# A change to a kernel

A Trainium2 kernel in Tile for eight cores. Each change is traced through the code before it is run; then its result is given, and at the end why.

## The inputs

From the reference program:

~~~python
kernel_name = 'mk_adaln_d1_jaxref_r8_544310'
~~~

The reference program's inputs, by name, type and shape, before any split over the cores:

~~~text
L0_attn_hidden_states: bfloat16 [8, 512, 128]
L0_attn_ln1_g: bfloat16 [128]
L0_attn_ln1_b: bfloat16 [128]
L0_attn_ln2_g: bfloat16 [128]
L0_attn_ln2_b: bfloat16 [128]
L0_attn_q_U: bfloat16 [128, 16, 48]
L0_attn_q_V: bfloat16 [16, 48, 8]
L0_attn_q_b: bfloat16 [16, 8]
L0_attn_k_U: bfloat16 [128, 16, 48]
L0_attn_k_V: bfloat16 [16, 48, 8]
L0_attn_k_b: bfloat16 [16, 8]
L0_attn_v_U: bfloat16 [128, 16, 48]
L0_attn_v_V: bfloat16 [16, 48, 8]
L0_attn_v_b: bfloat16 [16, 8]
L0_attn_out_U: bfloat16 [128, 96]
L0_attn_out_V: bfloat16 [96, 128]
L0_attn_out_b: bfloat16 [128]
L0_attn_fc1_U: bfloat16 [128, 64]
L0_attn_fc1_V: bfloat16 [64, 512]
L0_attn_fc1_b: bfloat16 [512]
L0_attn_fc2_U: bfloat16 [512, 64]
L0_attn_fc2_V: bfloat16 [64, 128]
L0_attn_fc2_b: bfloat16 [128]
L0_ffn_norm_weight: bfloat16 [128]
L0_ffn_router_w: bfloat16 [8, 128]
L0_ffn_sw1: bfloat16 [128, 512]
L0_ffn_sb1: bfloat16 [512]
L0_ffn_sw2: bfloat16 [512, 128]
L0_ffn_sb2: bfloat16 [128]
L0_ffn_ew1: bfloat16 [8, 128, 512]
L0_ffn_eb1: bfloat16 [8, 512]
L0_ffn_ew2: bfloat16 [8, 512, 128]
L0_ffn_eb2: bfloat16 [8, 128]
L0_c: bfloat16 [8, 128]
L0_wmod: bfloat16 [128, 768]
~~~

## The kernel

This version passes the check below.

~~~python
import contextlib
from concourse import mybir, bass
F = mybir.dt.float32
B = mybir.dt.bfloat16
R = mybir.dt.float32r
I32 = mybir.dt.int32
A = mybir.ActivationFunctionType
OP = mybir.AluOpType
AX = mybir.AxisListType
CORES = ("core_a", "core_b", "hbm")
NEG = -1.0e30
P = 128
NT = 4
def input_shard_spec():
    return {
        "L0_attn_hidden_states": (CORES, None, None),
        "L0_c": (CORES, None),
    }
def kernel(tc, ins, outs):
    nc = tc.nc
    g = lambda n: ins["L0_" + n]
    with (
        tc.sbuf_pool(name="per", bufs=1) as per,
        tc.sbuf_pool(name="wk", bufs=2) as wk,
        contextlib.ExitStack() as stack,
    ):
        ps0 = tc.psum_pool(name="ps0", bufs=2)
        ps = ps0.__enter__()
        dma = [nc.sync, nc.scalar, nc.gpsimd]
        def T(shape, dt, name):
            return per.tile(shape, dt, name=name)
        ccol = T([P, 1], B, "ccol")
        nc.scalar.dma_start(out=ccol[:], in_=g("c").rearrange("a p -> p a"))
        wmod = T([P, 768], B, "wmod")
        nc.scalar.dma_start(out=wmod[:], in_=g("wmod")[:, :])
        nc.scalar.preload_act_table_set("natural_log_exp_and_others")
        x_bf = T([P, NT, P], B, "x_bf")
        nc.sync.dma_start(out=x_bf[:], in_=g("attn_hidden_states")[0].rearrange("(n p) d -> p n d", p=P))
        U = {}
        V = {}
        for w in "kqv":
            U[w] = T([P, 768], B, "U" + w)
            V[w] = T([P, 6, 8], B, "V" + w)
        ldU = lambda w, e: e.dma_start(out=U[w][:], in_=g("attn_%s_U" % w).rearrange("d h r -> d (h r)"))
        ldV = lambda w, e: e.dma_start(out=V[w][:], in_=g("attn_%s_V" % w).rearrange("h r e -> (h r) e").rearrange("(p j) e -> p j e", j=6))
        ldU("k", nc.sync)
        ldV("k", nc.sync)
        ldU("q", nc.sync)
        ldV("q", nc.sync)
        prmA = T([4, P], B, "prmA")
        for r0, nm in ((0, "attn_k_b"), (1, "attn_q_b")):
            nc.sync.dma_start(out=prmA[r0:r0 + 1, :], in_=g(nm)[:, :].rearrange("h e -> (h e)").rearrange("(a p) -> a p", p=P))
        nc.sync.dma_start(out=prmA[2:3, :], in_=g("attn_ln1_g").rearrange("(a p) -> a p", p=P))
        nc.sync.dma_start(out=prmA[3:4, :], in_=g("attn_ln1_b").rearrange("(a p) -> a p", p=P))
        ldU("v", nc.sync)
        ldV("v", nc.sync)
        outU = T([P, 96], B, "outU")
        nc.sync.dma_start(out=outU[:], in_=g("attn_out_U")[:, :])
        outV = T([96, P], B, "outV")
        nc.sync.dma_start(out=outV[:], in_=g("attn_out_V")[:, :])
        prm = T([64, P], B, "prm")
        r = 0
        rows = {}
        for nm, n in (("attn_v_b", 1), ("attn_ln2_g", 1), ("attn_ln2_b", 1), ("attn_fc1_b", 4), ("ffn_norm_weight", 1),
                      ("ffn_sb1", 4), ("ffn_eb1", 32), ("ffn_router_w", 8)):
            ap = g(nm)
            src = ap[:, :] if len(ap.shape) == 2 else ap
            if len(ap.shape) == 1:
                src = ap.rearrange("(a p) -> a p", p=P)
            elif nm == "ffn_eb1":
                src = ap.rearrange("e (c p) -> (e c) p", p=P)
            elif nm == "attn_v_b":
                src = ap[:, :].rearrange("h e -> (h e)").rearrange("(a p) -> a p", p=P)
            nc.sync.dma_start(out=prm[r:r + n, :], in_=src)
            rows[nm] = r
            r += n
        nrows = r
        brow = T([1, 2, P], B, "brow")
        nc.sync.dma_start(out=brow[:, 0, :], in_=g("attn_out_b").rearrange("(a p) -> a p", a=1))
        nc.sync.dma_start(out=brow[:, 1, :], in_=g("attn_fc2_b").rearrange("(a p) -> a p", a=1))
        f1U = T([P, 64], B, "f1U")
        nc.sync.dma_start(out=f1U[:], in_=g("attn_fc1_U")[:, :])
        f1V = T([64, 512], B, "f1V")
        nc.sync.dma_start(out=f1V[:], in_=g("attn_fc1_V")[:, :])
        f2U = T([P, 4, 64], B, "f2U")
        nc.sync.dma_start(out=f2U[:], in_=g("attn_fc2_U").rearrange("(c p) r -> p c r", p=P))
        f2V = T([64, P], B, "f2V")
        nc.sync.dma_start(out=f2V[:], in_=g("attn_fc2_V")[:, :])
        eb2 = T([9, P], B, "eb2")
        nc.sync.dma_start(out=eb2[0:8, :], in_=g("ffn_eb2")[:, :])
        nc.sync.dma_start(out=eb2[8:9, :], in_=g("ffn_sb2").rearrange("(a p) -> a p", a=1))
        w1 = T([P, 9, 512], B, "w1")
        w2 = T([P, 9, 4, P], B, "w2")
        onesb = T([P, P], B, "onesb")
        nc.vector.memset(onesb[:], 1.0)
        zer = T([P, 512], B, "zer")
        nc.vector.memset(zer[:], 0.0)
        ident = T([P, P], B, "ident")
        nc.gpsimd.affine_select(out=ident[:], in_=onesb[:], compare_op=OP.is_equal, fill=0.0, base=0,
                                pattern=[[-1, P]], channel_multiplier=1)
        hm0 = T([P, 16], B, "hm0")
        hmask = T([P, 16], B, "hmask")
        nc.gpsimd.affine_select(out=hm0[:], in_=onesb[:, 0:16], compare_op=OP.is_ge, fill=0.0, base=0,
                                pattern=[[-8, 16]], channel_multiplier=1)
        nc.gpsimd.affine_select(out=hmask[:], in_=hm0[:], compare_op=OP.is_ge, fill=0.0, base=7,
                                pattern=[[8, 16]], channel_multiplier=-1)
        mA = T([P, P], B, "mA")
        nc.gpsimd.affine_select(out=mA[:], in_=zer[:, 0:P], compare_op=OP.is_ge, fill=NEG, base=0,
                                pattern=[[-1, P]], channel_multiplier=1)
        epsc = T([P, 1], F, "epsc")
        nc.vector.memset(epsc[:], 1e-5)
        kmask = T([P, 4], F, "kmask")
        nc.vector.tensor_reduce(kmask[:], hmask[:].rearrange("p (j hh) -> p hh j", j=4), axis=AX.X, op=OP.add)
        identR = T([P, P], R, "identR")
        nc.vector.tensor_copy(identR[:], ident[:])
        Va = T([P, NT, 16, 9], B, "Va")
        comb = T([P, NT, 8], F, "comb")
        cbb = T([P, NT, 9], B, "cbb")
        nhalf = T([P, 4], F, "nhalf")
        st = {}
        def act_rsqrt(out, var, n, tag):
            lv = wk.tile([P, n], F, name="lv" + tag)
            nc.scalar.activation(lv[:], var, A.Ln, bias=epsc[:])
            st["exp"] = nc.scalar.activation(out, lv[:], A.Exp, scale=-0.5)
        def pool_rsqrt(out, var, eps, n, tag):
            v = wk.tile([P, n], F, name="prs" + tag)
            nc.gpsimd.tensor_scalar(v[:], var, eps, None, op0=OP.add)
            return nc.gpsimd.tensor_tensor(out, v[:], nhalf[:, 0:n], op=OP.pow)
        ca = wk.tile([P, 1], F, name="ca")
        nc.vector.scalar_tensor_tensor(ca[:], ccol[:], -1.0, ccol[:], op0=OP.mult, op1=OP.max)
        ce = wk.tile([P, 1], F, name="ce")
        nc.scalar.activation(ce[:], ca[:], A.Exp, scale=-1.0)
        cn = wk.tile([P, 1], F, name="cn")
        nc.vector.scalar_tensor_tensor(cn[:], ccol[:], 0.0, ce[:], op0=OP.is_ge, op1=OP.max)
        cd = wk.tile([P, 1], F, name="cd")
        nc.vector.tensor_scalar(cd[:], ce[:], 1.0, None, op0=OP.add)
        nc.vector.tensor_mul(cn[:], cn[:], ccol[:])
        nc.vector.reciprocal(cd[:], cd[:])
        nc.vector.tensor_mul(cn[:], cn[:], cd[:])
        csil = T([P, P], B, "csil")
        nc.vector.tensor_scalar(csil[:], onesb[:], cn[:], None, op0=OP.mult)
        mod = T([P, 6, P], F, "mod")
        warm_ps = ps.tile([P, 512], F, name="dmy", bufs=1)
        def warm(n):
            for _ in range(n):
                nc.tensor.matmul(warm_ps[:], lhsT=onesb[:], rhs=zer[:], start=True, stop=True)
        pe_pro = tc.manual_schedule(engines={mybir.EngineType.PE})
        pe_pro.__enter__()
        warm(5)
        ups = {}
        def fold_t(w):
            ups[w] = ps.tile([P, 768], B, name="ex")
            for j in range(6):
                nc.tensor.transpose(ups[w][:, j * P:(j + 1) * P], U[w][:].rearrange("d (p j) -> d j p", j=6)[:, j, :], ident[:])
        fold_t("k")
        mps = ps.tile([P, 512], F, name="acc")
        nc.tensor.matmul(mps[:, 0:256], lhsT=csil[:], rhs=wmod[:, 0:256], start=True, stop=True)
        fold_t("q")
        warm(3)
        scA = T([P, P], F, "scA")
        nc.vector.tensor_scalar(scA[:], mps[:, P:2 * P], 1.0, None, op0=OP.add)
        nc.scalar.copy(mod[:, 0, :], mps[:, 0:P])
        def stats(src_of, n, tag):
            st = wk.tile([P, n, 6], F, name="st" + tag)
            mv = wk.tile([P, n, 2], F, name="mv" + tag)
            for i in range(n):
                nc.vector.bn_stats(st[:, i, :], src_of(i))
            for i in range(n):
                nc.vector.bn_aggr(mv[:, i, :], st[:, i, :])
            return mv
        bc = lambda t, n=NT: t.unsqueeze(1).to_broadcast([P, n, P])
        mv = stats(lambda i: x_bf[:, i, :], NT, "x")
        rs = wk.tile([P, NT], F, name="rsx")
        act_rsqrt(rs[:], mv[:, :, 1], NT, "x")
        h = T([P, NT, P], F, "h")
        xn = T([P, NT, P], F, "xn")
        n1 = T([P, NT, P], R, "n1")
        for i in range(NT):
            nc.vector.scalar_tensor_tensor(xn[:, i, :], x_bf[:, i, :], mv[:, i, 0:1], scA[:], op0=OP.subtract, op1=OP.mult)
        for i in range(NT):
            nc.vector.scalar_tensor_tensor(h[:, i, :], xn[:, i, :], rs[:, i:i + 1], mod[:, 0, :], op0=OP.mult, op1=OP.add)
        mv = stats(lambda i: h[:, i, :], NT, "h")
        rs = wk.tile([P, NT], F, name="rsh")
        act_rsqrt(rs[:], mv[:, :, 1], NT, "h")
        nmr = wk.tile([P, NT], F, name="nmrh")
        nc.vector.scalar_tensor_tensor(nmr[:], mv[:, :, 0], -1.0, rs[:], op0=OP.mult, op1=OP.mult)
        for i in range(NT):
            if i % 2:
                nc.scalar.activation(n1[:, i, :], h[:, i, :], A.Identity, bias=nmr[:, i:i + 1], scale=rs[:, i:i + 1])
            else:
                nc.vector.tensor_scalar(n1[:, i, :], h[:, i, :], mv[:, i, 0:1], rs[:, i:i + 1], op0=OP.subtract, op1=OP.mult)
        ISQ = 1.0 / (8.0 ** 0.5)
        Wfv = T([P, P], R, "Wfv")
        vbd = {}
        Wf = {}
        for w in "kqv":
            vbd[w] = T([P, 6, 16, 8], B, "vbd" + w)
            nc.gpsimd.tensor_tensor(vbd[w][:], V[w][:].unsqueeze(2).to_broadcast([P, 6, 16, 8]),
                                    hmask[:].unsqueeze(1).unsqueeze(3).to_broadcast([P, 6, 16, 8]), op=OP.mult)
        nc.gpsimd.memset(Va[:, :, :, 8:9], 1.0)
        nc.gpsimd.memset(cbb[:], 1.0)
        nc.gpsimd.memset(nhalf[:], -0.5)
        def fold(w):
            vb = vbd[w]
            ut = T([P, 768], B, "ut" + w)
            nc.scalar.copy(ut[:], ups[w][:])
            wps = ps.tile([P, 512], F, name="mx")
            for j in range(6):
                nc.tensor.matmul(wps[:, 0:P], lhsT=ut[:, j * P:(j + 1) * P], rhs=vb[:, j, :, :].rearrange("p h e -> p (h e)"),
                                 start=(j == 0), stop=(j == 5))
            Wf[w] = Wfv if w == "v" else T([P, P], R, "Wf" + w)
            nc.scalar.activation(Wf[w][:], wps[:, 0:P], A.Copy, scale=ISQ if w == "q" else 1.0)
        fold("k")
        fold("q")
        cpa = ps.tile([P, 512], B, name="pv", bufs=1)
        nc.tensor.transpose(cpa[:, 0:4], prmA[:], ident[0:4, 0:4])
        colA = T([P, 4], F, "colA")
        nc.vector.tensor_copy(colA[:], cpa[:, 0:4])
        qbs = T([P, 1], F, "qbs")
        nc.vector.tensor_scalar(qbs[:], colA[:, 1:2], ISQ, None, op0=OP.mult)
        kbm = T([P, 4], F, "kbm")
        nc.vector.tensor_scalar(kbm[:], kmask[:], colA[:, 0:1], None, op0=OP.mult)
        warm(6)
        fold_t("v")
        x1T = T([P, 512], R, "x1T")
        xps = [ps.tile([P, 512], F, name="acc") for _ in range(2)]
        for i in (2, 3, 0, 1):
            nc.tensor.matmul(xps[i // 2][:, (i % 2) * P:(i % 2 + 1) * P], lhsT=n1[:, i, :], rhs=identR[:], start=True, stop=True)
        nc.vector.tensor_scalar(x1T[:, 256:512], xps[1][:, 0:256], colA[:, 2:3], colA[:, 3:4], op0=OP.mult, op1=OP.add)
        nc.scalar.activation(x1T[:, 0:256], xps[0][:, 0:256], A.Identity, bias=colA[:, 3:4], scale=colA[:, 2:3])
        warm(2)
        fold("v")
        warm(1)
        pe_pro.__exit__(None, None, None)
        ps0.__exit__(None, None, None)
        psA = stack.enter_context(tc.psum_pool(name="psA", bufs=1, reuse_waits="tile"))
        psB_cm = tc.psum_pool(name="psB", bufs=1, reuse_waits="tile")
        psB = psB_cm.__enter__()
        def ext(dt=F, w=512):
            return psA.tile([P, w], dt, name="oth", bufs=1)
        def sct():
            return psB.tile([P, 2, 512], F, name="sc", bufs=3)
        QT = T([P, 512], R, "QT")
        KT = T([P, 4, 512], R, "KT")
        kps = sct()
        nc.tensor.matmul(kps[:, 0, :], lhsT=Wf["k"][:], rhs=x1T[:], start=True, stop=True)
        qps = sct()
        nc.tensor.matmul(qps[:, 0, :], lhsT=Wf["q"][:], rhs=x1T[:], start=True, stop=True)
        nc.scalar.activation(KT[:, 0, :], kps[:, 0, :], A.Identity, bias=kbm[:, 0:1], scale=kmask[:, 0:1])
        nc.vector.tensor_scalar(QT[:, 256:512], qps[:, 0, 256:512], qbs[:], None, op0=OP.add)
        KF = T([P, 512], F, "KF")
        nc.vector.tensor_scalar(KF[:], kps[:, 0, :], colA[:, 0:1], None, op0=OP.add)
        for hh in range(1, 4):
            nc.gpsimd.tensor_scalar(KT[:, hh, :], KF[:], kmask[:, hh:hh + 1], None, op0=OP.mult)
        nc.gpsimd.dma_start(out=w1[:, 8, :], in_=g("ffn_sw1")[:, :])
        nc.gpsimd.dma_start(out=w2[:, 8, :, :], in_=g("ffn_sw2").rearrange("(c p) o -> p c o", p=P))
        for e2 in range(4):
            nc.gpsimd.dma_start(out=w1[:, 2 * e2:2 * e2 + 2, :], in_=g("ffn_ew1")[2 * e2:2 * e2 + 2].rearrange("e d h -> d e h"))
            nc.gpsimd.dma_start(out=w2[:, 2 * e2:2 * e2 + 2, :, :], in_=g("ffn_ew2")[2 * e2:2 * e2 + 2].rearrange("e (c p) o -> p e c o", p=P))
        nc.vector.tensor_scalar(QT[:, 0:256], qps[:, 0, 0:256], qbs[:], None, op0=OP.add)
        def make_v():
            vps = ext()
            for i in range(NT):
                nc.tensor.matmul(vps[:, i * P:(i + 1) * P], lhsT=x1T[:, i * P:(i + 1) * P], rhs=Wfv[:], start=True, stop=True)
            nc.vector.tensor_copy(Va[:, :, :, 0:8], vps[:].rearrange("p (n h e) -> p n h e", n=NT, h=16))
        col = T([P, 64], F, "col")
        rw = T([P, 8], B, "rw")
        C = lambda nm, k=0: col[:, rows[nm] + k:rows[nm] + k + 1]
        def columns():
            cps = ext(B, 1024)
            nc.tensor.transpose(cps[:, 0:nrows], prm[0:nrows, :], ident[0:nrows, 0:nrows])
            nc.vector.tensor_copy(col[:, 0:nrows], cps[:, 0:nrows])
            nc.gpsimd.tensor_copy(rw[:], col[:, rows["ffn_router_w"]:rows["ffn_router_w"] + 8])
            vbb = st["vbb"] = T([P, P], B, "vbb")
            nc.gpsimd.tensor_scalar(vbb[:], onesb[:], C("attn_v_b"), 1.0, op0=OP.mult, op1=OP.mult)
        ouT = T([96, P], B, "ouT")
        fT = T([64, 5, P], B, "fT")
        Wo = T([P, P], B, "Wo")
        F1 = T([P, 512], B, "F1")
        F2 = T([P, 4, P], B, "F2")
        brows = T([P, 2, P], F, "brows")
        hb = T([P, NT, P], F, "hb")
        def ffold1():
            tps = ext(B, 1024)
            nc.tensor.transpose(tps[0:96, 0:P], outU[:], ident[:])
            nc.tensor.transpose(tps[0:64, P:2 * P], f1U[:], ident[:])
            for cki in range(4):
                nc.tensor.transpose(tps[0:64, (2 + cki) * P:(3 + cki) * P], f2U[:, cki, :], ident[:])
            nc.vector.tensor_copy(ouT[:], tps[0:96, 0:P])
            nc.vector.tensor_copy(fT[:], tps[0:64, P:6 * P].rearrange("p (a b) -> p a b", b=P))
        def ffold2():
            wps = ext()
            nc.tensor.matmul(wps[:, 0:P], lhsT=ouT[:], rhs=outV[:], start=True, stop=True)
            nc.vector.tensor_copy(Wo[:], wps[:, 0:P])
        def ffold3():
            wps = ext()
            nc.tensor.matmul(wps[:], lhsT=fT[:, 0, :], rhs=f1V[:], start=True, stop=True)
            nc.vector.tensor_copy(F1[:], wps[:])
        def ffold4():
            wps = ext()
            for cki in range(4):
                nc.tensor.matmul(wps[:, cki * P:(cki + 1) * P], lhsT=fT[:, 1 + cki, :], rhs=f2V[:], start=True, stop=True)
            nc.vector.tensor_mul(F2[:], wps[:].rearrange("p (a b) -> p a b", b=P), bc(gate["a"][:]))
        scB = T([P, P], F, "scB")
        xg = T([P, NT, P], F, "xg")
        def scale_w2():
            for e in (8, 0, 1, 2, 3, 4, 5, 6, 7):
                nc.gpsimd.tensor_mul(w2[:, e, :, :], w2[:, e, :, :], bc(gate["b"][:]))
                if e == 8:
                    nc.gpsimd.tensor_mul(eb2[:], eb2[:], gate["b"][0:9, :])
        gate = {}
        def mod_rest():
            mp2 = ext()
            nc.tensor.matmul(mp2[:], lhsT=csil[:], rhs=wmod[:, 256:768], start=True, stop=True)
            nc.vector.tensor_copy(mod[:, 2:6, :], mp2[:].rearrange("p (a b) -> p a b", b=P))
            for nm, i in (("a", 2), ("b", 5)):
                s = T([P, P], F, "gs" + nm)
                nc.gpsimd.tensor_scalar(s[:], mod[:, i, :], 0.0, 2.0, op0=OP.is_ge, op1=OP.mult)
                nc.gpsimd.tensor_scalar(s[:], s[:], -1.0, 1.0, op0=OP.add, op1=OP.mult)
                gt = T([P, P], F, "gate" + nm)
                nc.gpsimd.tensor_mul(gt[:], s[:], mod[:, i, :])
                nc.gpsimd.tensor_scalar(gt[:], gt[:], 0.25, 1.0, op0=OP.max, op1=OP.mult)
                nc.gpsimd.tensor_mul(gt[:], gt[:], s[:])
                gate[nm] = gt
            nc.gpsimd.tensor_scalar(scB[:], mod[:, 4, :], 1.0, 1.0, op0=OP.add, op1=OP.mult)
        def ffold5():
            bps = ext()
            nc.tensor.matmul(bps[:, 0:P], lhsT=st["vbb"][:], rhs=Wo[:], start=True, stop=False, skip_group_check=True)
            nc.tensor.matmul(bps[:, 0:P], lhsT=onesb[0:1, :], rhs=brow[:, 0, :], start=False, stop=True, skip_group_check=True)
            nc.tensor.matmul(bps[:, P:2 * P], lhsT=onesb[0:1, :], rhs=brow[:, 1, :], start=True, stop=True, skip_group_check=True)
            nc.vector.tensor_copy(brows[:], bps[:, 0:2 * P].rearrange("p (a b) -> p a b", b=P))
            nc.gpsimd.tensor_add(hb[:], h[:], bc(brows[:, 0, :]))
            t = T([P, P], F, "gfb")
            nc.gpsimd.tensor_mul(t[:], gate["a"][:], brows[:, 1, :])
            nc.gpsimd.tensor_add(xg[:], x_bf[:], bc(t[:]))
        rj = lambda j: slice(32 * j, 32 * j + 32)
        units = [(3, jp, (hh,)) for hh in range(4) for jp in range(2)]
        units += [(2, jp, (hh,)) for hh in range(4) for jp in range(2)]
        units += [(1, jp, (2 * x, 2 * x + 1)) for x in range(2) for jp in range(2)]
        units += [(0, jp, (0, 1, 2, 3)) for jp in range(2)]
        pTs = {}
        pvt = {}
        def pvtile():
            st["pv"] = psA.tile([P, 512], F, name="pv", bufs=1)
            return st["pv"][:, 0:288].rearrange("p (a h e) -> p a h e", a=2, e=9)
        def warm2(n):
            if 0 in pvt:
                for _ in range(n):
                    nc.tensor.matmul(st["pv"][:, 288:512], lhsT=onesb[:], rhs=zer[:, 0:224], start=True, stop=True, skip_group_check=True)
        def front(u):
            s, jp, hhs = units[u]
            W = (s + 1) * P
            n = len(hhs)
            sc = sct()
            for k, hh in enumerate(hhs):
                for b in range(2):
                    j = 2 * jp + b
                    nc.tensor.matmul(sc[:, b, k * W:(k + 1) * W], lhsT=QT[rj(j), s * P:(s + 1) * P], rhs=KT[rj(j), hh, 0:W],
                                     start=(k == 0), stop=False, skip_group_check=True)
            for k in range(n):
                for b in range(2):
                    nc.tensor.matmul(sc[:, b, (k + 1) * W - P:(k + 1) * W], lhsT=ident[:], rhs=mA[:], start=False, stop=True, skip_group_check=True)
            small = n > 2
            nm = wk.tile([P, 2, n], B if small else F, name="nm%d" % n, bufs=4)
            nc.vector.tensor_reduce(nm[:], sc[:, :, 0:n * W].rearrange("p b (k w) -> p b k w", w=W), axis=AX.X, op=OP.max, negate=True)
            def finish():
                ex = wk.tile([P, 2, n, W], B, name="ex%d" % (n * W), bufs=4)
                if small:
                    for b in range(2):
                        nc.tensor.matmul(sc[:, b, :].rearrange("p (k w) -> p k w", w=W), lhsT=ident[:],
                                         rhs=nm[:, b, :].unsqueeze(2).to_broadcast([P, n, W]), start=False, stop=True, skip_group_check=True)
                    st["exp"] = nc.scalar.activation(ex[:].rearrange("p b n w -> p b (n w)"), sc[:], A.Exp)
                else:
                    for b in range(2):
                        for k in range(n):
                            st["exp"] = nc.scalar.activation(ex[:, b, k, :], sc[:, b, k * W:(k + 1) * W], A.Exp, bias=nm[:, b, k:k + 1])
                pT = wk.tile([P, 2, n, s + 1, P], B, name="pT%d" % (n * W), bufs=6)
                nc.sync.dma_start_transpose(out=pT[:].rearrange("p b n k q -> p (b n k) q"), in_=ex[:].rearrange("p b n w -> p (b n w)"))
                pTs[u] = pT
            return finish
        def back(u):
            s, jp, hhs = units[u]
            G = 0 if s >= 2 else 1
            if G not in pvt:
                pvt[G] = pvtile()
            pT = pTs.pop(u)
            for b in range(2):
                for k, hh in enumerate(hhs):
                    hd = 4 * (2 * jp + b) + hh
                    for kt in range(s + 1):
                        nc.tensor.matmul(pvt[G][:, s % 2, hd, :], lhsT=pT[:, b, k, kt, :], rhs=Va[:, kt, hd, :],
                                         start=(kt == 0), stop=(kt == s), skip_group_check=True)
        def normalise(G):
            ctx = T([P, 2, 16, 8], B, "ctx%d" % G)
            rd = wk.tile([P, 2, 16], F, name="rd")
            nc.vector.reciprocal(rd[:], pvt[G][:, :, :, 8])
            nc.vector.tensor_mul(ctx[:], pvt[G][:, :, :, 0:8], rd[:].unsqueeze(3).to_broadcast([P, 2, 16, 8]))
            return ctx
        G1, G2 = (2, 2), (0, 2)
        fillers = [None, make_v, None, mod_rest, None, columns, None, ffold1, None, ffold2, None, ffold3, None, ffold4, None, ffold5, scale_w2]
        xm = T([P, NT, P], F, "xm")
        x2T = T([P, 512], B, "x2T")
        nT = T([P, 512], B, "nT")
        cbT = T([9, 512], B, "cbT")
        nosync = mybir.DependencyInfo(mybir.DependencyClass.NoSync, mybir.DependencyReason.DATA)
        def mid(G, ctx, oth):
            t0, n = G
            N = n * P
            sl = slice(t0 * P, t0 * P + N)
            tg = slice(t0, t0 + n)
            v2 = lambda t: t.rearrange("p (a b) -> p a b", b=P)
            cp = oth(B, 1024)
            for o in range(n):
                nc.tensor.transpose(cp[:, o * P:(o + 1) * P], ctx[:, o, :, :].rearrange("p h e -> p (h e)"), ident[:])
            cT = wk.tile([P, N], B, name="cT")
            nc.vector.tensor_copy(cT[:], cp[:, 0:N])
            yield
            ap = oth()
            for o in range(n):
                nc.tensor.matmul(ap[:, o * P:(o + 1) * P], lhsT=cT[:, o * P:(o + 1) * P], rhs=Wo[:], start=True, stop=True)
            h2 = wk.tile([P, n, P], F, name="h2")
            nc.vector.tensor_add(h2[:], v2(ap[:, 0:N]), hb[:, tg, :])
            mv2 = stats(lambda o: h2[:, o, :], n, "m")
            rs2 = wk.tile([P, n], F, name="rs2")
            if t0 == 2:
                act_rsqrt(rs2[:], mv2[:, :, 1], n, "m")
                po = None
            else:
                po = pool_rsqrt(rs2[:], mv2[:, :, 1], 1e-5, n, "a")
            xh = wk.tile([P, n, P], F, name="xh")
            xi = nc.gpsimd.tensor_mul(xh[:], h2[:], bc(gate["a"][:], n))
            if po:
                tc.add_manual_dep(xi.ins, po.ins.name, nosync, reason="the root first")
            nc.gpsimd.tensor_add(xh[:], xh[:], xg[:, tg, :])
            yield
            n2 = wk.tile([P, n, P], B, name="n2")
            for o in range(n):
                nc.vector.tensor_scalar(n2[:, o, :], h2[:, o, :], mv2[:, o, 0:1], rs2[:, o:o + 1], op0=OP.subtract, op1=OP.mult)
            tp = oth(B, 1024)
            for o in range(n):
                nc.tensor.transpose(tp[:, o * P:(o + 1) * P], n2[:, o, :], ident[:])
            nc.vector.tensor_scalar(x2T[:, sl], tp[:, 0:N], C("attn_ln2_g"), C("attn_ln2_b"), op0=OP.mult, op1=OP.add)
            yield
            gl = wk.tile([P, 4, N], B, name="gl")
            for c2 in range(2):
                hp = psC.tile([P, 512], F, name="ha", bufs=2)
                for c in (2 * c2, 2 * c2 + 1):
                    o = (c % 2) * N
                    nc.tensor.matmul(hp[:, o:o + N], lhsT=F1[:, c * P:(c + 1) * P], rhs=x2T[:, sl], start=True, stop=True)
                for c in (2 * c2, 2 * c2 + 1):
                    o = (c % 2) * N
                    gi = nc.scalar.activation(gl[:, c, :], hp[:, o:o + N], A.Gelu_apprx_tanh, bias=C("attn_fc1_b", c))
                    tc.add_manual_dep(gi.ins, st["exp"].ins.name, nosync, reason="one table load")
            yield
            mp = oth()
            for c in range(4):
                for o in range(n):
                    nc.tensor.matmul(mp[:, o * P:(o + 1) * P], lhsT=gl[:, c, o * P:(o + 1) * P], rhs=F2[:, c, :], start=(c == 0 and o == 0), stop=(c == 3),
                                     skip_group_check=True)
            nc.vector.tensor_add(xm[:, tg, :], v2(mp[:, 0:N]), xh[:])
            mv3 = stats(lambda o: xm[:, t0 + o, :], n, "m")
            rs3 = wk.tile([P, n], F, name="rs3")
            pool_rsqrt(rs3[:], mv3[:, :, 1], 1e-5, n, "b")
            h3 = wk.tile([P, n, P], F, name="h3")
            for o in range(n):
                nc.vector.scalar_tensor_tensor(h3[:, o, :], xm[:, t0 + o, :], mv3[:, o, 0:1], scB[:], op0=OP.subtract, op1=OP.mult)
            yield
            for o in range(n):
                nc.vector.scalar_tensor_tensor(h3[:, o, :], h3[:, o, :], rs3[:, o:o + 1], mod[:, 3, :], op0=OP.mult, op1=OP.add)
            sq = wk.tile([P, P], F, name="sq")
            ms = wk.tile([P, n], F, name="ms")
            for o in range(n):
                nc.vector.tensor_tensor_reduce(sq[:], h3[:, o, :], h3[:, o, :], 1.0 / 128.0, 1e-8, OP.mult, OP.add, ms[:, o:o + 1])
            rr = wk.tile([P, n], F, name="rr")
            nc.gpsimd.tensor_tensor(rr[:], ms[:], nhalf[:, 0:n], op=OP.pow)
            yield
            nn = wk.tile([P, n, P], B, name="nn")
            for o in range(n):
                nc.vector.tensor_scalar(nn[:, o, :], h3[:, o, :], rr[:, o:o + 1], None, op0=OP.mult)
            tp = oth(B, 1024)
            for o in range(n):
                nc.tensor.transpose(tp[:, o * P:(o + 1) * P], nn[:, o, :], ident[:])
            nc.vector.tensor_scalar(nT[:, sl], tp[:, 0:N], C("ffn_norm_weight"), None, op0=OP.mult)
            yield
            lp = oth()
            for o in range(n):
                nc.tensor.matmul(lp[:, o * 8:o * 8 + 8], lhsT=nT[:, (t0 + o) * P:(t0 + o + 1) * P], rhs=rw[:], start=True, stop=True)
            pr = wk.tile([P, n, 8], F, name="pr")
            nc.scalar.activation(pr[:], lp[:, 0:n * 8].rearrange("p (a b) -> p a b", b=8), A.Tanh, scale=0.5)
            nc.vector.tensor_scalar(pr[:], pr[:], 0.5, 0.5, op0=OP.mult, op1=OP.add)
            m8 = wk.tile([P, n, 8], F, name="m8")
            pm = wk.tile([P, n, 8], F, name="pm")
            for o in range(n):
                nc.vector.max(m8[:, o, :], pr[:, o, :])
                nc.vector.scalar_tensor_tensor(pm[:, o, :], pr[:, o, :], m8[:, o, 1:2], pr[:, o, :], op0=OP.is_ge, op1=OP.mult)
            dn = wk.tile([P, n], F, name="dn")
            nc.vector.tensor_reduce(dn[:], pm[:], axis=AX.X, op=OP.add)
            nc.vector.tensor_scalar(dn[:], dn[:], 1e-6, None, op0=OP.add)
            nc.vector.reciprocal(dn[:], dn[:])
            nc.vector.tensor_mul(cbb[:, tg, 0:8], pm[:], dn[:].unsqueeze(2).to_broadcast([P, n, 8]))
            nc.vector.tensor_mul(comb[:, tg, :], pm[:], dn[:].unsqueeze(2).to_broadcast([P, n, 8]))
            yield
            tp = oth(B, 1024)
            for o in range(n):
                nc.tensor.transpose(tp[0:9, o * P:(o + 1) * P], cbb[:, t0 + o, :], ident[:])
            nc.vector.tensor_copy(cbT[:, sl], tp[0:9, 0:N])
            yield
        acc = T([P, NT, P], F, "moeacc")
        mine = T([P, NT, P], B, "mine")
        seen = set()
        def hidden(e, t0, n):
            N = n * P
            hs = wk.tile([P, 4, 512], B, name="hs", bufs=3)
            bias = lambda c: C("ffn_sb1", c) if e == 8 else C("ffn_eb1", e * 4 + c)
            per_bank = 512 // N
            def step(c0):
                if n == 4:
                    act = c0 != 1
                else:
                    act = c0 == 0 or e % 2 == 0
                hp = psC.tile([P, 512], F, name="ha" if act else "hd", bufs=2 if act else 1)
                for c in range(c0, c0 + per_bank):
                    o = (c - c0) * N
                    nc.tensor.matmul(hp[:, o:o + N], lhsT=w1[:, e, c * P:(c + 1) * P], rhs=nT[:, t0 * P:t0 * P + N], start=True, stop=True)
                for c in range(c0, c0 + per_bank):
                    o = (c - c0) * N
                    if act:
                        nc.scalar.activation(hs[:, c, 0:N], hp[:, o:o + N], A.Relu, bias=bias(c))
                    else:
                        nc.vector.tensor_scalar(hs[:, c, 0:N], hp[:, o:o + N], bias(c), 0.0, op0=OP.add, op1=OP.max)
            return hs, [lambda c0=c0: step(c0) for c0 in range(0, 4, per_bank)]
        def output(e, t0, n, hs, last=()):
            box = []
            def step(o):
                if not box:
                    box.append(psC.tile([P, 512], F, name="acc", bufs=3))
                op_ = box[0][:, o * P:(o + 1) * P]
                t = t0 + o
                for c in range(4):
                    nc.tensor.matmul(op_, lhsT=hs[:, c, o * P:(o + 1) * P], rhs=w2[:, e, c, :], start=(c == 0), stop=(c == 3 and e != 8))
                if e == 8:
                    nc.tensor.matmul(op_, lhsT=cbT[:, t * P:(t + 1) * P], rhs=eb2[:], start=False, stop=True)
                if o < n - 1:
                    return
                if e == 8:
                    sl = slice(t0, t0 + n)
                    nc.vector.tensor_add(acc[:, sl, :], box[0][:, 0:n * P].rearrange("p (a b) -> p a b", b=P), (acc if t0 in seen else xm)[:, sl, :])
                else:
                    for k in range(n):
                        t = t0 + k
                        nc.vector.scalar_tensor_tensor((mine if t in last else acc)[:, t, :], box[0][:, k * P:(k + 1) * P], comb[:, t, e:e + 1],
                                                       (acc if t in seen else xm)[:, t, :], op0=OP.mult, op1=OP.add)
                seen.update(range(t0, t0 + n))
            return [lambda o=o: step(o) for o in range(n)]
        def weave(a, b):
            steps = [((i + 0.5) / len(a), 0, f) for i, f in enumerate(a)] + [((i + 0.5) / len(b), 1, f) for i, f in enumerate(b)]
            for _, _, f in sorted(steps, key=lambda x: x[:2]):
                f()
        def warm3(n):
            if n:
                w = psC.tile([P, 512], F, name="hd", bufs=1)
                for _ in range(n):
                    nc.tensor.matmul(w[:], lhsT=onesb[:], rhs=zer[:], start=True, stop=True)
        with tc.manual_schedule(engines={mybir.EngineType.PE}):
            pend = {}
            backs = list(range(16))
            hook = {}
            for u in range(len(units) + 1):
                if u < len(units):
                    pend[u] = front(u)
                if u - 1 in pend:
                    pend.pop(u - 1)()
                want = u - 5 if u < 17 else {17: 14, 18: 16}.get(u, 16)
                while backs and backs[0] < want:
                    back(backs.pop(0))
                if u == 18:
                    ctx1 = normalise(0)
                    m1 = mid(G1, ctx1, ext)
                if u in (19, 20):
                    next(m1)
                f = fillers.pop(0) if fillers else None
                if f:
                    f()
        with tc.manual_schedule(engines={mybir.EngineType.PE, mybir.EngineType.DVE}):
            next(m1)
            psB_cm.__exit__(None, None, None)
            psC = stack.enter_context(tc.psum_pool(name="psC", bufs=2, reuse_waits="tile"))
            next(m1)
            for u in range(16, len(units) - 1):
                back(u)
            next(m1)
            back(len(units) - 1)
            ctx2 = normalise(1)
            m2 = mid(G2, ctx2, lambda dt=F, w=512: psA.tile([P, w], dt, name="pv", bufs=1))
            warm3(0)
            next(m1)
            next(m2)
            next(m1)
            next(m2)
            h0, s0 = hidden(0, 2, 2)
            weave(s0, [])
            next(m1)
            next(m2)
            next(m2)
            jobs = [(1, 2, 2), (2, 2, 2), (3, 2, 2), (8, 2, 2)] + [(e, 0, 4) for e in range(4, 8)] + [(e, 0, 2) for e in (8, 0, 1, 2, 3)]
            extra = {(2, 2, 2): [m2], (3, 2, 2): [m1, m2], (8, 2, 2): [m2], (4, 0, 4): [m2], (6, 0, 4): [m2]}
            cur = (0, 2, 2), h0
            for i, j in enumerate(jobs + [None]):
                for m in extra.get(j, ()):
                    next(m)
                hn, sn = hidden(*j) if j else (None, [])
                (e, t0, n), hc = cur
                last = (2, 3) if e == 7 else (0, 1) if j is None else ()
                weave(sn, output(e, t0, n, hc, last))
                cur = j, hn
        for G in (G1, G2):
            every = T([P, 8, 2 * P], B, "every%d" % G[0])
            with tc.collective(replica_groups=[list(range(8))], shared_outs=[every[:]], sems=1) as cc:
                (recv,) = cc.sems
                cc.remote_dma_broadcast_einops(every[:], mine[:, G[0]:G[0] + 2, :].rearrange("p n d -> p (n d)"), remote_sem=recv, repeat="R p f -> S p R f")
                cc.wait_inc(recv, 16, acquire=[every[:]])
            for o in range(2):
                s0 = (G[0] + o) * P
                (nc.sync, nc.scalar)[o].dma_start(out=outs[0][:, s0:s0 + P, :].rearrange("r p d -> p r d"), in_=every[:, :, o * P:(o + 1) * P])
~~~

## The check

Each version is built for the chip and then run in the instruction-level simulator with its race detector on. The run must end, and the outputs must be finite and agree with the reference within bounds. A version can fail by a data race, a semaphore race, a deadlock, NaN or inf, wrong values, a read of memory that it has not written, or a refusal by the build. The simulator fills memory that was never written with NaN and refuses most reads of bytes that still belong to an earlier tile. Tile gives a tile its slot at its first write; tiles of one tag take their slots in the order in which the code first writes them, while other ready work may be reordered; a deadlock over slots is found when the kernel is built.

## Change 1, to the kernel above

~~~diff
--- before.py
+++ after.py
@@ -487,11 +487,13 @@
                 nc.tensor.matmul(lp[:, o * 8:o * 8 + 8], lhsT=nT[:, (t0 + o) * P:(t0 + o + 1) * P], rhs=rw[:], start=True, stop=True)
             pr = wk.tile([P, n, 8], F, name="pr")
             nc.scalar.activation(pr[:], lp[:, 0:n * 8].rearrange("p (a b) -> p a b", b=8), A.Tanh, scale=0.5)
+            yield
             nc.vector.tensor_scalar(pr[:], pr[:], 0.5, 0.5, op0=OP.mult, op1=OP.add)
             m8 = wk.tile([P, n, 8], F, name="m8")
             pm = wk.tile([P, n, 8], F, name="pm")
             for o in range(n):
                 nc.vector.max(m8[:, o, :], pr[:, o, :])
+            for o in range(n):
                 nc.vector.scalar_tensor_tensor(pm[:, o, :], pr[:, o, :], m8[:, o, 1:2], pr[:, o, :], op0=OP.is_ge, op1=OP.mult)
             dn = wk.tile([P, n], F, name="dn")
             nc.vector.tensor_reduce(dn[:], pm[:], axis=AX.X, op=OP.add)
@@ -508,6 +510,7 @@
         acc = T([P, NT, P], F, "moeacc")
         mine = T([P, NT, P], B, "mine")
         seen = set()
+        split = ((3, 2), (8, 2), (8, 0), (1, 0), (3, 0))
         def hidden(e, t0, n):
             N = n * P
             hs = wk.tile([P, 4, 512], B, name="hs", bufs=3)
@@ -517,7 +520,7 @@
                 if n == 4:
                     act = c0 != 1
                 else:
-                    act = c0 == 0 or e % 2 == 0
+                    act = c0 == 0 or (e, t0) not in split
                 hp = psC.tile([P, 512], F, name="ha" if act else "hd", bufs=2 if act else 1)
                 for c in range(c0, c0 + per_bank):
                     o = (c - c0) * N
@@ -595,24 +598,24 @@
             warm3(0)
             next(m1)
             next(m2)
+            warm3(0)
             next(m1)
-            next(m2)
+            warm3(0)
             h0, s0 = hidden(0, 2, 2)
             weave(s0, [])
+            next(m2)
             next(m1)
-            next(m2)
-            next(m2)
             jobs = [(1, 2, 2), (2, 2, 2), (3, 2, 2), (8, 2, 2)] + [(e, 0, 4) for e in range(4, 8)] + [(e, 0, 2) for e in (8, 0, 1, 2, 3)]
-            extra = {(2, 2, 2): [m2], (3, 2, 2): [m1, m2], (8, 2, 2): [m2], (4, 0, 4): [m2], (6, 0, 4): [m2]}
+            extra = {(1, 2, 2): [m2, m1], (2, 2, 2): [m2], (3, 2, 2): [m2, m1], (8, 2, 2): [m2, m2, m2], (4, 0, 4): [m2], (5, 0, 4): [m2]}
             cur = (0, 2, 2), h0
             for i, j in enumerate(jobs + [None]):
-                for m in extra.get(j, ()):
-                    next(m)
                 hn, sn = hidden(*j) if j else (None, [])
                 (e, t0, n), hc = cur
                 last = (2, 3) if e == 7 else (0, 1) if j is None else ()
                 weave(sn, output(e, t0, n, hc, last))
                 cur = j, hn
+                for m in extra.get(j, ()):
+                    next(m)
         for G in (G1, G2):
             every = T([P, 8, 2 * P], B, "every%d" % G[0])
             with tc.collective(replica_groups=[list(range(8))], shared_outs=[every[:]], sems=1) as cc:
~~~

### Trace

1. The hunks in order.
 - Hunk 1: `mid` gains a `yield` after the Tanh that writes `pr`, and the `nc.vector.max` / `is_ge` loop becomes two loops over `m8`, `pm`.
 - Hunk 2: a constant `split` of (e, t0) pairs.
 - Hunk 3: in `hidden`, n=2 jobs pick tag `ha` (2 slots) or `hd` (1 slot) by `split`.
 - Hunk 4: `warm3(0)` calls are added, the `next(m1)`/`next(m2)` calls before the job loop change, `extra` is rewritten, and the `for m in extra` loop moves below `weave`.

2. Two-loop max. For n=2 the order becomes max(0), max(1), stt(0), stt(1). `m8[:, o, 1:2]` is still written by max(o) before stt(o) reads it, in separate columns of one tile. Operands are unchanged in kind. Closed.

3. The new yield keeps `pr` alive between stages. `pr` has wk bufs=2, and one is written by m1 and one by m2, so no third tile asks for a slot. `lp` is read only by the Tanh before the yield, so its single `oth` or `pv` slot is released by that Tanh. Closed.

4. `split`. For n=2, per_bank = 512 // 256 = 2, so c0 is 0 or 2. c0=0 always takes `ha`; c0=2 takes `hd` only for the five listed pairs. Each `hp` is filled by two 256-column matmuls, 2 KiB in all, and emptied by Relu or a DVE tensor_scalar with the same `hs` columns. Both engines may read PSUM and write bf16 SBUF. `warm3(0)` skips its body through `if n:`. Closed.

5. Stage numbers of `mid` now: 1 cT; 2 h2/xh; 3 x2T; 4 gl; 5 xm/h3; 6 rr; 7 nT; 8 lp and Tanh; 9 `cbb` and `comb`; 10 cbT. Before the change stage 8 also wrote `comb`, and cbT was stage 9.

6. Calls before the job loop. For m1: u=19 and 20 give 1, 2; the call before `psB_cm.__exit__` gives 3; the next two give 4 and 5; then 6 after the first `warm3(0)`, 7 after the second, and 8 after `weave(s0, [])`. For m2: stage 1, then stage 2. `hidden(0, 2, 2)` reads `nT` columns 256:512, written by m1 stage 7, so that read is served.

7. First trip, i=0, j=(1,2,2), cur=(0,2,2). `weave(sn, output(0, 2, 2, h0, ()))` runs both output steps. At o=1, with e=0, the code issues `scalar_tensor_tensor(... comb[:, t, e:e + 1] ...)` for t=2 and t=3. Has m1 stage 9 been traced? Its `next` stands in `extra[(1, 2, 2)] = [m2, m1]`, and that loop now comes after `weave`. So `nc.vector.tensor_mul(comb[:, tg, :], ...)` for tg=2:4 follows the read in the code.

8. Does anything else fill `comb`? It is made by `T([P, NT, 8], F, "comb")` and its only writer is stage 9. The memset to 1.0 goes to `cbb`, another tile. `per` has bufs=1 and no other tile of that name. Could reordering rescue it? The block has `manual_schedule` over PE and DVE; both instructions are on DVE, so the read stays ahead. A dependency tracker would make the later write wait for the read, not the reverse. The read at i=0 finds no bytes written under that name.

9. Remaining places. m1 stage 10 comes after i=2, before `output(8,2,2)` at i=4 reads `cbT`. m2 runs 3, 4, 5 after i=0, 1, 2, then 6, 7, 8 after i=3, 9 after i=4, 10 after i=5. `hidden(4,0,4)` at i=4 needs m2 stage 7: met. `output(4,0,4)` at i=5 needs `comb` columns 0:2 from stage 9: met. `output(8,0,2)` at i=9 needs stage 10: met. Jobs (1,2,2) onward find m1 stage 9 done. Only the first output is early.

10. Consequence. `comb[:, 2, 0:1]` and `comb[:, 3, 0:1]` are read before any write on every schedule. Since a tile gets its slot at its first write, this tile has no slot yet at the read; a refusal as a read of unwritten memory fits best. Where the bytes are merely read, they are NaN and reach `acc`; a build that stalls on the missing slot would appear as a deadlock. The forecast is the unwritten read, met at the first trip of the job loop.

Verdict before the run: it reads memory that it has not written, or goes out of bounds (chance of passing: 3 in 100).

### Result

The version read memory that it had not written, or went out of bounds.

~~~text
concourse.bass_interp.WorkerFailure: Worker process crashed during simulation: 1 (exit code 1), 2 (exit code 1), 3 (exit code 1), 4 (exit code 1), 5 (exit code 1), 6 (exit code 1), 7 (exit code 1), 8 (exit code 1)
Worker 1 raised RuntimeError: Attempt to read data for sbuf tensor comb_177 (id: 37) accessed memory that's uninitialized
(The other workers' errors are in this exception's `raised`, and on stderr.)
~~~

## Trying a fix

Step 7 found it: `comb_177` in the message is the tile `comb`, read by `output(0, 2, 2)` before stage 9 of `m1`. The repair tried here traces that stage ahead of the job loop, leaving the new place of the `extra` loop intact.

~~~diff
--- before.py
+++ after.py
@@ -606,6 +606,7 @@
             next(m2)
             next(m1)
+            next(m1)
             jobs = [(1, 2, 2), (2, 2, 2), (3, 2, 2), (8, 2, 2)] + [(e, 0, 4) for e in range(4, 8)] + [(e, 0, 2) for e in (8, 0, 1, 2, 3)]
-            extra = {(1, 2, 2): [m2, m1], (2, 2, 2): [m2], (3, 2, 2): [m2, m1], (8, 2, 2): [m2, m2, m2], (4, 0, 4): [m2], (5, 0, 4): [m2]}
+            extra = {(1, 2, 2): [m2], (2, 2, 2): [m2], (3, 2, 2): [m2, m1], (8, 2, 2): [m2, m2, m2], (4, 0, 4): [m2], (5, 0, 4): [m2]}
             cur = (0, 2, 2), h0
             for i, j in enumerate(jobs + [None]):
~~~

Stage 9 of `m1` now writes `comb` for tiles 2 and 3 before the first `output` reads it. Removing one `m1` from `extra` keeps ten calls, so stage 10 still follows the third trip. The moved stage runs on DVE alone, takes no PSUM slot and waits only for a Tanh already traced. The remaining risk is a slot or race fault hidden behind the early read; the counts of `m2` show none. Chance of passing: 91 in 100.

The patched version passed the check.

The run confirms the order of `comb` and the counts of `next`; the patched version was not run on a chip. The patch cures the fault, but gives up m1's gap between stages 8 and 9, which now run back to back; m2 keeps its gap. The forecast's "waits only for a Tanh already traced" leaves out a dependency: stage 9 also writes `cbb`, which must come after the Pool's `nc.gpsimd.memset(cbb[:], 1.0)`, traced long before. The code shows no other place to mend.

## Why change 1 failed

The rule, from the code and the message: a read issued before a tile's only write gets unwritten bytes, and a dependency makes the later write wait for that read. Before the change, stage 8 of `mid` still held the combine, and its `next(m1)` stood ahead of the job loop.

A chip would be harmed as well: by the code, the stale contents of `comb` would scale the first expert's output into `acc` (not run).

The trace in hindsight. Steps 6 to 8 decided it, and they hold: the stage count of `m1`, the combine in the first `weave`, and the single writer of `comb`.

Step 10 left three forms open: a refused read, NaN in `acc`, or a stall over a slot. The message settles the refused read, met in simulation, so the build did finish. The message shows the read reaching the memory of a named tensor. The verdict did not need the remark that the tile has no slot at the read. The patched version moves only stage 9 of `m1`, and its pass agrees with the other stage counts in step 9.

To carry over. When a generator gains a `yield` or its `next` calls move past a consumer, recount the stages at the first read of each part of a tile, and check that the stage writing that part has already been traced.
